# A change to a kernel

A Trainium2 kernel in raw Bass. Each change is traced through the code before it is run; then its result is given, and at the end why.

## The inputs

From the reference program:

~~~python
kernel_name = 'mk_gnn_resnorm_d4_gnn_r32_65c6c1'
~~~

The reference program's inputs, by name, type and shape:

~~~text
x: float32 [3125, 128]
src: int32 [53125]
dst: int32 [53125]
edge_attr_9: float32 [53125, 9]
edge_weight: float32 [53125]
L0_gnn_W_in: float32 [128, 128]
L0_gnn_b_in: float32 [128]
L0_gnn_Wq: float32 [128, 128]
L0_gnn_bq: float32 [128]
L0_gnn_Wk: float32 [128, 128]
L0_gnn_bk: float32 [128]
L0_gnn_Wv: float32 [128, 128]
L0_gnn_bv: float32 [128]
L2_gnn_W: float32 [128, 128]
L2_gnn_att_src: float32 [4, 32]
L2_gnn_att_dst: float32 [4, 32]
L2_gnn_bias: float32 [128]
L2_gnn_gamma: float32 [128]
L2_gnn_beta: float32 [128]
L3_gnn_w0: float32 [32, 1, 32]
L3_gnn_w1: float32 [32, 1, 32]
L3_gnn_w2: float32 [32, 1, 32]
L3_gnn_w3: float32 [32, 1, 32]
L3_gnn_w4: float32 [32, 1, 32]
~~~

## The kernel

This version passes the check below. Parts that the changes do not touch are left out, as marked.

~~~python
import numpy as np
import concourse.bass as bass
from concourse import mybir
from contextlib import ExitStack
F32 = mybir.dt.float32
I32 = mybir.dt.int32
BF16 = mybir.dt.bfloat16
ALU = mybir.AluOpType
ACT = mybir.ActivationFunctionType
AX = mybir.AxisListType.X
P = 128
N = 3125
E = 53125
D = 128
G = 4
GE = G * P
NG = 2 * -(-E // (2 * GE))
EP = NG * GE
TN = -(-N // P)
NC = TN * P
TW = TN + 1
NP = TW * P
TX = 28
# ... lines 24 to 28 left out
RING = 4
FIRST_FILLS, QUAD_FILLS = 4, 2
# ... lines 31 to 33 left out
S = 4
T = NG * G // S
R = P // S
class Stage:
# ... lines 38 to 47 left out
    def sb(self, name, shape, dtype=F32):
        return self.stack.enter_context(self.nc.sbuf_tensor(f"{self.name}_{name}", shape, dtype))
    def ps(self, name, shape):
        size = int(np.prod(shape[1:]))
        bank = self.stack.enter_context(self.nc.psum_tensor(f"{self.name}_{name}", [P, -(-size // 512) * 512], F32))
        dims = " ".join(f"d{k}" for k in range(1, len(shape)))
        sizes = {f"d{k}": shape[k] for k in range(2, len(shape))}
        return bank[0:shape[0], 0:size].rearrange(f"p ({dims}) -> p {dims}", **sizes)
    def sem(self, name):
        self.sems.append(self.nc.alloc_semaphore(name=f"{self.name}_{name}"))
        return self.sems[-1]
# ... lines 59 to 63 left out
def prepare(nc, d, c, zeros, fill):
    with Stage(nc, "prep") as s:
        names = ("cur", "prv", "src", "src_t", "dst_t", "before_t", "to_node", "from_node", "after", "grow", "trash_i")
        cur, prv, src, src_t, dst_t, before_t, to_node, from_node, after, grow, trash_i = (
            s.sb(name, [P, T * S], I32) for name in names)
# ... lines 69 to 81 left out
        loaded, zeroed, made, iotas, ones, chained, brk_ready, key_ready, stored = (
            s.sem(n) for n in ("loaded", "zeroed", "made", "iotas", "ones", "chained", "brk_ready", "key_ready",
# ... lines 84 to 87 left out
        def _(sp):
# ... lines 89 to 94 left out
            sp.dma_start(from_node[:], bc(d.stream_bases[0, :], 0, P)).then_inc(loaded, 16)
            for t in range(S):
                sp.dma_start(by_slot[t * R:(t + 1) * R, :], bc(d.slot_bases[t, :], 0, R)).then_inc(loaded, 16)
            sp.dma_start(borders[:], bc(d.borders, 0, R)).then_inc(loaded, 16)
# ... lines 99 to 111 left out
        def _(act):
# ... lines 113 to 115 left out
        def _(pool):
            nc.gpsimd.memset(c.ident[:], 1.0).then_inc(ones, 1)
# ... lines 118 to 130 left out
        def _(dve):
# ... lines 132 to 149 left out
            nc.vector.scalar_tensor_tensor(key[:], cur[:], float(NC), src[:], ALU.mult,
                                           ALU.add).then_inc(key_ready, 1)
# ... lines 152 to 177 left out
def node_tables(nc, c, s, loads, fix, w_row, stores, hidden=None, b_row=None, beside=None,
                clean=()):
    width, Q = w_row.shape[1], 4
    two, tiles = range(2), range(Q)
# ... lines 182 to 188 left out
    loaded, cleared, weights, chained, staged, transposed, xt_ready, hid, ht_ready, multiplied, rows_ready = (
        s.sem(n) for n in ("loaded", "cleared", "weights", "chained", "staged", "transposed", "xt_ready", "hid",
                           "ht_ready", "multiplied", "rows_ready"))
    stored = [s.sem(f"stored{b}") for b in two]
    cleaned = s.sem("cleaned")
# ... lines 194 to 196 left out
    def _(pool):
# ... lines 198 to 207 left out
    def _(sp):
# ... lines 209 to 226 left out
    def _(dve):
# ... lines 228 to 232 left out
        def stage(q, b):
            nc.vector.tensor_copy(xs[b][:], c.x[:, bass.ds(q * Q, Q), :]).then_inc(staged, 1)
        def out(q, i, b):
            dve.wait_ge(stored[b], (i + 1) * (16 * len(stores)))
            for t in tiles:
# ... lines 238 to 240 left out
                else:
                    nc.vector.tensor_tensor(rows[b][:, t, :], p_rows[t][:], b_row[:],
                                            ALU.add).then_inc(rows_ready, 1)
# ... lines 244 to 249 left out
        dve.sem_inc(cleared, 1)
        dve.wait_ge(loaded, 16 * len(loads))
        fix.finish(chain)
        dve.sem_inc(weights, 1)
        dve.sem_inc(rows_ready, Q)
        for b in two:
            dve.sem_inc(stored[b], 16 * len(stores))
# ... lines 257 to 259 left out
    def _(act):
        def quad(q, i, b):
            act.wait_ge(transposed, q + 2)
            nc.scalar.copy(xt[b][:], p_xt[b][:]).then_inc(xt_ready, 1)
            if hidden:
                act.wait_ge(hid, q + 1)
                nc.scalar.activation(ht[b][:], p_ht[b][:], ACT.Identity, bias=hidden[1][:]).then_inc(ht_ready, 1)
# ... lines 267 to 269 left out
    def _(pe):
        def transpose(q, b):
            pe.wait_ge(staged, q + 1)
            for t in tiles:
                last = nc.tensor.transpose(p_xt[b][:, t, :], xs[b][:, t, :], c.ident[:])
            last.then_inc(transposed, 1)
# ... lines 276 to 287 left out
        pe.sem_inc(transposed, 1)
# ... lines 289 to 293 left out
def attention_tables(nc, d, c, fill, fill_extra, filled):
    with Stage(nc, "qkv") as s:
# ... lines 296 to 305 left out
        def beside(sp, when, quad=None):
# ... lines 307 to 310 left out
            else:
                done = 2 * FIRST_FILLS + QUAD_FILLS * (TX // 4)
                fill(sp, done, TN - done)
                fill_extra(sp)
                sp.wait_ge(filled, 16 * (TN + 1))
        node_tables(nc, c, s, loads, Fix(lambda chain: None, finish), w_qkv,
                    [(d.q_rows, 0, D), (d.kv_rows, D, 3 * D)], (w_in, b_in), b_qkv, beside,
                    [c.acc[:], c.den[:]])
def gat_tables(nc, d, c):
    H, HD = 4, 32
    with Stage(nc, "gatw") as s:
        w = s.sb("w", [P, D])
        b0 = s.sb("b0", [P, 1])
        heads = s.sb("heads", [P, D + 2 * R])
        loads = [(w[:], d.W2)]
        for n, att in enumerate((d.att_src, d.att_dst)):
            for h in range(H):
                col = D + n * R + h
                loads.append((heads[h * HD:(h + 1) * HD, col:col + 1], att[h, :].rearrange("(p o) -> p o", o=1)))
        def clear(chain):
            chain(nc.vector.memset(b0[:], 0.0))
            chain(nc.vector.tensor_copy(heads[:, 0:D], c.ident[:]))
            chain(nc.vector.memset(heads[:, D:], 0.0))
        node_tables(nc, c, s, loads, Fix(clear, lambda chain: None), heads,
                    [(d.xw_rows, 0, D + R), (d.dst_rows, D + R, D + 2 * R)], (w, b0), clean=[c.acc[:], c.den[:]])
U = 32
TPW = D + 7 * U
def tensor_tables(nc, d, c):
    C0, C1 = (1 / 64) ** 0.5 / 10 ** 0.5, (3 / 96) ** 0.5 / 10 ** 0.5
    third = 3 ** -0.5
    scale = [C0, C1 * third, C1 * third, C0 * third, C1]
    with Stage(nc, "tpw") as s:
# ... lines 343 to 346 left out
        for i in range(3):
            comp = slice(U + i, P, 3)
# ... lines 349 to 352 left out
        def finish(chain):
            chain(nc.vector.tensor_scalar(w[:, 0:U], w[:, 0:U], scale[0], None, ALU.mult))
            chain(nc.vector.tensor_scalar(w[:, U:D].rearrange("p (w i) -> p i w", i=3), v2[:], scale[2], None,
                                          ALU.mult))
            chain(nc.vector.tensor_scalar(sU, sU, scale[1], None, ALU.mult))
            for n in range(2):
                chain(nc.vector.tensor_scalar(sV[:, n], sV[:, n], scale[3 + n], None, ALU.mult))
        node_tables(nc, c, s, loads, Fix(clear, finish), w, [(d.tp_rows, 0, TPW)], clean=[c.acc[:, 0:2, :]])
def pipeline(engine, slot, ahead, behind=0):
    assert behind <= RING
    first = 1
    last = (NG - ahead) // RING
    for g in range(-ahead, first * RING):
        slot(g // RING, g % RING)
    with engine.Fori(first, last) as turn:
        for place in range(RING):
            slot(turn, place)
    for g in range(last * RING, NG + behind):
        slot(g // RING, g % RING)
def later(turn, place, k):
    return turn + (place + k) // RING, (place + k) % RING
def read_bases(engine, bases, registers, g):
    engine.reg_load(registers, bases[0:1, bass.ds(g * G, G)])
    return [engine.snap(r, min_val=0, max_val=NC - 1) for r in registers]
def inside(turn, place):
    return not isinstance(turn, int) or 0 <= turn * RING + place < NG
def scatter_half(pool, d, c, g, half):
    b = g % RING
    if half == 0:
        if g >= RING:
            pool.wait_ge(c.scattered[b], g // RING * (G * 16))
            pool.sem_inc(c.landed, 1)
    for t in (2 * half, 2 * half + 1):
        pool.indirect_dma_start(d.A.rearrange("(n o) -> n o", o=1),
                                bass.IndirectOffsetOnAxis(ap=c.to[:, g * G + t:g * G + t + 1], axis=0),
                                c.add[:, g * G + t:g * G + t + 1], None).then_inc(c.scattered[b], 16)
def stream_softmax(nc, d, c, name, H, window, table, V0, scatter):
    dots = H == 8
    WD, TD, HD = window.shape[1], table.shape[1], D // H
    with Stage(nc, name) as s:
        ring, two, streams = range(RING), range(2), range(S)
# ... lines 394 to 398 left out
        pick_t = [s.sb(f"pick_t{b}", [P, S, P]) for b in two]
        gaps = [s.sb(f"gaps{b}", [P, P + 1]) for b in two]
        run = s.sb("run", [P, P])
        top = [s.sb(f"top{b}", [P, P]) for b in two]
        ends = s.sb("ends", [P, 2])
        step_up = s.sb("step_up", [P, 1])
        decay = [s.sb(f"decay{b}", [P, 1]) for b in ring]
        decay_s = s.sb("decay_s", [P, S])
        less = s.sb("less", [P, P])
        prob_t = s.sb("prob_t", [P, P])
        msg = [s.sb(f"msg{b}", [P, S, D]) for b in two]
        spread = s.sb("spread", [P, P])
        ref = s.sb("ref", [R, 3, S])
        late = s.sb("late", [R, 3, S])
        most = s.sb("most", [R, 3])
# ... lines 414 to 430 stand in the diff
        else:
            raw = [s.sb(f"raw{b}", [P, P]) for b in two]
            prob = [s.sb(f"prob{b}", [P, S, R]) for b in ring]
# ... lines 434 to 440 stand in the diff
            repeats = s.sb("repeats", [P, G])
            to_f = s.sb("to_f", [P, G])
            before = s.sb("before", [1, TN, NG])
            need_f = s.sb("need_f", [1, TN])
            keyed = [s.sem(f"keyed{b}") for b in ring]
            same_ready, chosen, added, targets, sums, needed = (s.sem(n) for n in (
                "same_ready", "chosen", "added", "targets", "sums", "needed"))
        ready = [s.sem(f"ready{b}") for b in ring]
        gathered = [s.sem(f"gathered{b}") for b in ring]
        brk_in = [s.sem(f"brk_in{k}") for k in two]
        (passed, began, gapped, awayed, picked, flipped, evacuated, expanded, multiplied, scored, turned, ran, topped,
         risen, rested, lowered, decayed, masked, exped, returned, copied, probs, messages, summed,
         done) = (s.sem(n) for n in (
             "passed", "began", "gapped", "awayed", "picked", "flipped", "evacuated", "expanded", "multiplied", "scored",
             "turned", "ran", "topped", "risen", "rested", "lowered", "decayed", "masked", "exped", "returned",
# ... lines 456 to 461 stand in the diff
        def waiting(engine):
            def wait(counter, turn, b, n=1, steps=1):
                engine.wait_ge(counter, turn * (RING * steps) + (b * steps + n))
            return wait
        def at_least(turn, b, n):
            return not isinstance(turn, int) or turn * RING + b >= n
        @block.sync
        def _(sp):
            def load(turn, b):
                g = turn * RING + b
                if not (isinstance(turn, int) and turn == 0):
                    sp.wait_ge(used, turn * RING + (b - RING + 1))
                for t, base in enumerate(read_bases(sp, c.stream_bases, base_regs, g)):
                    sp.dma_start(win[b][:, t, :], window[bass.ds(base, P), :]).then_inc(ready[b], 16)
                if scatter:
                    if not (isinstance(turn, int) and turn == 0):
                        sp.wait_ge(same_ready, turn * (RING * G) + (b - RING + 1) * G)
                    sp.dma_start(key_row[b][:], bc(d.key[bass.ds(g * GE, GE)], 0, P)).then_inc(keyed[b], 16)
            used = expanded if dots else turned
            base_regs = [sp.alloc_register(f"{name}_base{t}") for t in streams]
            for part, (a, z) in enumerate(((0, EARLY * P + 1), (EARLY * P + 1, T * P + 1))):
                for t in streams:
                    sp.dma_start(brk[t * R:(t + 1) * R, a:z], bc(d.brk[t * T * P + a:t * T * P + z], 0, R)).then_inc(
# ... lines 485 to 493 left out
        def _(pool):
            AHEAD = 3
            issued = 0
            for g in range(-AHEAD, NG):
                ahead, b = g + AHEAD, (g + AHEAD) % RING
                if ahead < NG:
                    if ahead >= RING:
                        pool.wait_ge(messages, ahead - RING + 1)
                    pool.sem_inc(passed, 1)
                    for t in streams:
                        pool.indirect_dma_start(
                            gat[b][:, t, :], None, table,
                            bass.IndirectOffsetOnAxis(ap=c.index[:, ahead * S + t:ahead * S + t + 1],
                                                      axis=0)).then_inc(gathered[b], 16)
                while scatter and g >= 0 and issued * NG < (g + 1) * 2 * BESIDE_GATHERS:
                    part, half = issued // 2, issued % 2
                    if half == 0:
                        pool.wait_ge(targets, part + 1)
                        pool.wait_ge(sums, part + 1)
# ... lines 513 to 515 left out
        def _(act):
            wait = waiting(act)
            def one_hots(turn, b):
                g = turn * RING + b
                if at_least(turn, b, 1):
                    wait(picked, turn, b, 0)
                for t in streams:
                    nc.scalar.activation(away[:, t, :], c.iota[:], ACT.Abs,
                                         bias=c.back[:, bass.ds(g * S + t, 1)]).then_inc(awayed, 1)
            def one_hots_end(turn, b):
                wait(awayed, turn, b, S, S)
                if at_least(turn, b, RING):
                    wait(summed, turn, b, 1 - RING)
                nc.scalar.activation(pick[b][:], away[:], ACT.Relu, scale=-1.0, bias=1.0).then_inc(picked, 1)
            def across(turn, b):
                wait(flipped, turn, b)
                if at_least(turn, b, 2):
                    wait(expanded if dots else turned, turn, b, -1)
                nc.scalar.copy(pick_t[b % 2][:], p_pick[:]).then_inc(evacuated, 1)
            def given_back(turn, b):
                wait(returned, turn, b)
# ... lines 537 to 548 stand in the diff
                                                scale=c.count[:, bass.ds((turn * RING + b) * S + t, 1)])
                last.then_inc(probs, 1)
            def fetch(turn, b):
                wait(turned, turn, b)
                if at_least(turn, b, 2):
                    wait(scored, turn, b, -1)
                nc.scalar.copy(raw[b % 2][:], p_score[:]).then_inc(fetched, 1)
# ... lines 556 to 565 stand in the diff
                    wait(returned, turn, b, 0)
                nc.scalar.activation(prob_t[:], less[:], ACT.Exp).then_inc(exped, 1)
            def gap(turn, b):
# ... lines 569 to 575 stand in the diff
                    if stage and inside(*later(turn, b, k)):
# ... lines 577 to 583 stand in the diff
        def _(dve):
            wait = waiting(dve)
            def repeated(turn, b):
                dve.wait_ge(keyed[b], (turn + 1) * 16)
                if at_least(turn, b, 1):
                    wait(added, turn, b, 0)
                g = turn * RING + b
                for t in range(G):
                    nc.vector.scalar_tensor_tensor(
                        same[t][:], key_row[b][:, 0:(t + 1) * P], c.key[:, bass.ds(g * G + t, 1)],
                        earlier[:, (G - 1 - t) * P:], ALU.is_equal, ALU.mult,
                        accum_out=repeats[:, t:t + 1]).then_inc(same_ready, 1)
            def choose(turn, b):
                wait(same_ready, turn, b, G, G)
                nc.vector.scalar_tensor_tensor(to_f[:], repeats[:], 1.0, c.cell[:, bass.ds((turn * RING + b) * G, G)],
                                               ALU.is_equal, ALU.mult).then_inc(chosen, 1)
            def target(turn, b):
                wait(chosen, turn, b)
                own = bass.ds((turn * RING + b) * G, G)
# ... lines 603 to 609 stand in the diff
                wait(expanded, turn, b)
                nc.vector.tensor_tensor(prod[:], p_exp[:], gat[b][:, :, 0:D], ALU.mult).then_inc(multiplied, 1)
            def scores(turn, b):
                wait(multiplied, turn, b)
                nc.vector.tensor_reduce(score[b % 2][:, :, 0:H], prod[:].rearrange("p t (d h) -> p t h d", h=H), AX,
                                        ALU.add).then_inc(scored, 1)
            def leak(turn, b):
                wait(fetched, turn, b)
                if at_least(turn, b, 1):
                    wait(lowered, turn, b, 0)
                nc.vector.scalar_tensor_tensor(score[:], raw[b % 2][:], 0.2, raw[b % 2][:], ALU.mult,
                                               ALU.max).then_inc(scored, 1)
            def maximum_so_far(turn, b):
                wait(turned if dots else scored, turn, b)
                wait(gapped, turn, b)
                nc.vector.tensor_tensor_scan(run[:], gaps[b % 2][:, 0:P],
                                             p_score[:] if dots else score[:], top[(b + 1) % 2][:, P - 1:P],
                                             ALU.add, ALU.max).then_inc(ran, 1)
            def maximum(turn, b):
                wait(ran, turn, b)
                nc.vector.tensor_tensor_scan(top[b % 2][:, ::-1],
                                             gaps[b % 2][:, P:0:-1], run[:, ::-1], -MASK, ALU.add, ALU.max).then_inc(topped, 1)
            def rise(turn, b):
                wait(topped, turn, b)
                if at_least(turn, b, 1):
                    wait(decayed, turn, b, 0)
                nc.vector.tensor_scalar(step_up[:], top[b % 2][:, 0:1], top[(b + 1) % 2][:, P - 1:P], 0.0,
                                        ALU.subtract, ALU.max).then_inc(risen, 1)
            def first_top(turn, b):
                if at_least(turn, b, 1):
                    wait(rested, turn, b, 0)
                nc.vector.scalar_tensor_tensor(ends[:, 0:1], top[b % 2][:, 0:1],
                                               c.first[:, bass.ds(turn * RING + b, 1)], ends[:, 0:1],
                                               ALU.add, ALU.max).then_inc(rested, 1)
            def lower(turn, b):
                wait(topped, turn, b)
                if at_least(turn, b, 1):
                    wait(exped, turn, b, 0)
                nc.vector.tensor_tensor(less[:], p_score[:] if dots else score[:], top[b % 2][:],
                                        ALU.subtract).then_inc(lowered, 1)
            def message(turn, b):
                if at_least(turn, b, 2):
                    wait(summed, turn, b, -1)
                values = gat[b][:, :, V0:V0 + D].rearrange(pattern, h=H)
                out = msg[b % 2][:].rearrange(pattern, h=H)
                if dots:
                    wait(copied, turn, b)
                    chance = bc(p_prob[:, :, 0:H], 2, HD)
                else:
                    wait(probs, turn, b)
                    chance = bc(prob[b][:, :, 0:H], 3, HD)
                nc.vector.tensor_tensor(out, values, chance, ALU.mult).then_inc(messages, 1)
            bases = []
            def find_bases(turn, b):
                bases[:] = read_bases(dve, c.stream_bases, base_regs, turn * RING + b)
            def accumulate(turn, b):
# ... lines 666 to 680 stand in the diff
                                                   ALU.add).then_inc(done, 1)
            if dots:
                order = [(1, product), (1, scores), (0, message), (-1, find_bases), (-1, accumulate),
                         (1, total_weight if scatter else None), (2, repeated if scatter else None),
                         (1, maximum_so_far), (2, choose if scatter else None), (1, maximum),
                         (2, target if scatter else None), (1, lower), (1, rise), (1, first_top)]
            else:
                order = [(1, leak), (1, maximum_so_far), (1, maximum), (1, lower), (1, rise), (1, first_top),
                         (0, message), (-1, find_bases), (-1, accumulate)]
            def slot(turn, b):
                for k, stage in order:
                    if stage and inside(*later(turn, b, k)):
                        stage(*later(turn, b, k))
            base_regs = [dve.alloc_register(f"{name}_base{t}") for t in streams]
            heads = c.fold[:, 0:H]
            if dots:
# ... lines 697 to 702 left out
            if dots:
                for b in two:
                    nc.vector.memset(score[b][:], 0.0).then_inc(began, 1)
            if scatter:
# ... lines 707 to 709 left out
            if scatter:
# ... lines 711 to 713 left out
                nc.vector.tensor_reduce(need_f[:], before[:], AX, ALU.add).then_inc(needed, 1)
                dve.wait_ge(needed, 2)
                nc.vector.tensor_copy(c.need[:], need_f[:]).then_inc(needed, 1)
            pipeline(dve, slot, 2, 1)
# ... lines 718 to 723 left out
            if scatter:
                dve.wait_ge(needed, 3)
            dve.wait_ge(topped, NG)
            dve.wait_ge(rested, NG)
            chain(nc.vector.tensor_copy(ends[:, 1:2], top[(NG - 1) % 2][:, P - 1:P]))
            dve.wait_ge(joined, 1)
            p_first, p_last = (p_ends[:, :, k] for k in two)
            chain(nc.vector.tensor_tensor(ref[:], bc(p_first, 1, 3), c.starts_at[:], ALU.add))
            chain(nc.vector.tensor_tensor(late[:], bc(p_last, 1, 3), c.ends_at[:], ALU.add))
            chain(nc.vector.tensor_tensor(ref[:], ref[:], late[:], ALU.max))
            chain(nc.vector.tensor_reduce(most[:], ref[:], AX, ALU.max))
            chain(nc.vector.tensor_tensor(ref[:], ref[:], bc(most[:], 2, S), ALU.subtract))
# ... lines 736 to 742 stand in the diff
                at = [c.acc[:, t, bass.ds(borders[i + 1], 1)] for t in streams]
                own = c.den[:, bass.ds(borders[i + 1], 1)]
                chain(*[nc.vector.tensor_tensor(at[t], at[t], p_factor[:, i, t:t + 1], ALU.mult) for t in streams],
                      nc.vector.tensor_tensor(own, own, p_own[:, i:i + 1], ALU.mult))
        @block.tensor
        def _(pe):
            wait = waiting(pe)
            def flip(turn, b):
                wait(picked, turn, b)
                if at_least(turn, b, 1):
                    wait(evacuated, turn, b, 0)
                for t in streams:
                    last = nc.tensor.transpose(p_pick[:, t, :], pick[b][:, t, :], c.ident[:])
                last.then_inc(flipped, 1)
            def expand(turn, b):
                pe.wait_ge(ready[b], (turn + 1) * (S * 16))
                wait(evacuated, turn, b)
                if at_least(turn, b, 1):
                    wait(multiplied, turn, b, 0)
                for t in streams:
                    last = nc.tensor.matmul(p_exp[:, t, :], pick_t[b % 2][:, t, :], win[b][:, t, :], start=True,
                                            stop=True)
                last.then_inc(expanded, 1)
            def turn_scores(turn, b):
                wait(scored, turn, b)
                if at_least(turn, b, 1):
                    wait(lowered, turn, b, 0)
                nc.tensor.matmul(p_score[:], score[b % 2][:].rearrange("p s r -> p (s r)"), c.ident[:], start=True,
                                 stop=True).then_inc(turned, 1)
            def sum_scores(turn, b):
                pe.wait_ge(ready[b], (turn + 1) * (S * 16))
                wait(evacuated, turn, b)
                pe.wait_ge(gathered[b], (turn + 1) * (S * 16))
                if at_least(turn, b, 1):
                    wait(fetched, turn, b, 0)
                for t in streams:
                    nc.tensor.matmul(p_score[t * R:(t + 1) * R, :], gat[b][:, t, D:D + R], c.ident[:], start=True,
                                     stop=False)
                for t in streams:
                    last = nc.tensor.matmul(p_score[t * R:(t + 1) * R, :], win[b][:, t, :], pick_t[b % 2][:, t, :],
                                            start=False, stop=True)
# ... lines 784 to 794 stand in the diff
            def give_back(turn, b):
                wait(exped, turn, b)
                if at_least(turn, b, 1):
# ... lines 798 to 816 stand in the diff
                         (1, give_back)]
            else:
                order = [(2, sum_scores), (3, flip), (1, give_back), (0, sum_up)]
            def slot(turn, b):
                for k, stage in order:
                    if stage and inside(*later(turn, b, k)):
                        stage(*later(turn, b, k))
            pe.wait_ge(began, STARTS)
            pipeline(pe, slot, 3)
            pe.wait_ge(chained, 1)
            pe.wait_ge(lowered, NG)
            for t in streams:
                last = nc.tensor.matmul(p_ends[:, t, :], c.ident[:, t * R:(t + 1) * R], ends[:], start=True, stop=True)
            last.then_inc(joined, 1)
            pe.wait_ge(given, 1)
            nc.tensor.matmul(p_factor, spread[0:R, :], factor[:], start=True, stop=True)
            for t in streams:
                last = nc.tensor.matmul(p_own[t * R:(t + 1) * R, :], c.ident[0:R, 0:R], factor[:, :, t], start=True,
                                        stop=True)
            last.then_inc(joined, 1)
def finish_layer(nc, d, c, name, copies=2, divide=None, inner=None, out=None, scatters=()):
    with Stage(nc, name) as s:
        y = s.sb("y", [P, TN, D])
        square = s.sb("square", [P, D])
        sums = s.sb("sums", [P, TN])
# ... lines 842 to 846 left out
        BANKS = 3
        p_y = [s.ps(f"p_y{k}", [P, 4, P]) for k in range(BANKS)]
        p_den = [s.ps(f"p_den{k}", [P, 4, R]) for k in range(BANKS)]
        loaded, chained, flipped, taken, meaned, squared, asked, rooted, shifted, ended, stored = (
            s.sem(n) for n in ("loaded", "chained", "flipped", "taken", "meaned", "squared", "asked", "rooted",
# ... lines 852 to 857 left out
        def _(sp):
# ... lines 859 to 869 left out
        def _(pool):
# ... lines 871 to 873 left out
            if inner:
                pool.wait_ge(loaded, 48)
                nc.gpsimd.tensor_tensor(x_beta[:], x, bc(rows[:, 2, :], 1, TN), ALU.add).then_inc(shifted, 1)
        @block.tensor
        def _(pe):
            for q, (a, z) in enumerate(quads):
                if q >= BANKS:
                    pe.wait_ge(taken, q - BANKS + 1)
                if divide:
                    for t in range(a, z):
                        nc.tensor.matmul(p_den[q % BANKS][:, t - a, 0:divide[1]], c.den[:, t * P:(t + 1) * P],
                                         c.fold[:, 0:divide[1]], start=True, stop=True)
                for t in range(a, z):
                    for k in range(copies):
                        last = nc.tensor.matmul(p_y[q % BANKS][:, t - a, :], c.acc[:, k, t * P:(t + 1) * P],
                                                c.ident[:], start=k == 0, stop=k == copies - 1)
                last.then_inc(flipped, 1)
        @block.scalar
        def _(act):
# ... lines 893 to 903 left out
        def _(dve):
# ... lines 905 to 910 left out
            def mean(a, z):
                nc.vector.tensor_scalar(less_mean[:, a:z], sums[:, a:z], -1.0 / D, None, ALU.mult).then_inc(meaned, 1)
            def deviation(n):
                dve.wait_ge(squared, (n + 1) * TN)
                nc.vector.tensor_scalar(var[:], var[:], 1.0 / D, EPS, ALU.mult, ALU.add).then_inc(asked, 1)
                dve.wait_ge(rooted, n + 1)
                chain(nc.vector.reciprocal(std[:], std[:]))
            if divide:
                epsilon, heads, pattern = divide
                den = s.sb("den", [P, 4, heads])
            if inner:
                dve.wait_ge(loaded, 48)
            for q, (a, z) in enumerate(quads):
                dve.wait_ge(flipped, q + 1)
                bank, size = p_y[q % BANKS], z - a
                if divide:
                    every = p_den[q % BANKS][:, 0:size, 0:heads]
                    chain(nc.vector.tensor_scalar(den[:, 0:size, :], every, epsilon, 1.0e-30, ALU.add, ALU.max))
                    chain(nc.vector.reciprocal(den[:, 0:size, :], den[:, 0:size, :]))
                    order = "p t d h" if pattern == "(d h)" else "p t h d"
                    by_head = f"p t {pattern} -> {order}"
                    chain(nc.vector.tensor_tensor(
                        y[:, a:z, :].rearrange(by_head, h=heads), bank[:, 0:size, :].rearrange(by_head, h=heads),
                        bc(den[:, 0:size, :], 2 if pattern == "(d h)" else 3, D // heads), ALU.mult))
                made = y[:, a:z, :] if divide else bank[:, 0:size, :]
                chain(*[nc.vector.scalar_tensor_tensor(
                    y[:, t, :], made[:, t - a, :], 1.0, rows[:, 0, :] if inner else x[:, t, :], ALU.mult, ALU.add,
                    accum_out=sums[:, t:t + 1]) for t in range(a, z)])
                dve.sem_inc(taken, 1)
                mean(a, z)
            dve.wait_ge(meaned, len(quads))
            if inner:
                deviation(0)
                dve.wait_ge(shifted, 1)
                for a, z in quads:
                    chain(*[nc.vector.scalar_tensor_tensor(
                        y[:, t, :], y[:, t, :], less_mean[:, t:t + 1], rows[:, 1, :], ALU.add, ALU.mult)
# ... lines 948 to 958 left out
def propagate(nc, d, c, scatters):
    SLOTS, KEEP = 3, 6
    TAIL, HALF, EXTRA = TN - 1, P // 2, TN
    order = list(range(12)) + [TAIL] + list(range(12, TAIL))
# ... lines 963 to 970 left out
    with Stage(nc, "prop") as s:
        kept = [s.sb(f"kept{k}", [P, NC])[:] for k in range(KEEP - 2)] + [c.acc[:, 3, 0:NC], c.den[:, 0:NC]]
# ... lines 973 to 982 left out
        x_flipped, x01_ready, h_ready, evacuated, block_done, flipped, tail_in = (
            s.sem(n) for n in ("x_flipped", "x01_ready", "h_ready", "evacuated", "block_done", "flipped", "tail_in"))
        x_stored, h_crossed, extra_in, gathered, folded, added, scattered = (
            s.sem(n) for n in ("x_stored", "h_crossed", "extra_in", "gathered", "folded", "added", "scattered"))
        kept_in = [s.sem(f"kept_in{k}") for k in range(KEEP)]
        landed = [s.sem(f"landed{k}") for k in range(SLOTS)]
        used = [s.sem(f"used{k}") for k in range(SLOTS)]
# ... lines 990 to 992 left out
        SOON = len(quads) - 3
        back = list(range(SOON, len(quads))) + list(range(SOON))
# ... lines 995 to 998 left out
        def _(sp):
            def load_kept(k):
                sp.dma_start(kept[k], A[k]).then_inc(kept_in[k], 16)
# ... lines 1002 to 1008 left out
            def load_ring(i, k):
                slot, turn = (k - KEEP) % SLOTS, (k - KEEP) // SLOTS
                sp.wait_ge(used[slot], i * turns + (turn + 1))
                sp.dma_start(ring[slot][:], A[k]).then_inc(landed[slot], 16)
            sp.dma_start(d.x_rows.rearrange("(t p) f -> p t f", p=P), c.x[:, 0:TN, :]).then_inc(x_stored, 16)
            for k in range(SLOTS):
                sp.sem_inc(used[k], 1)
# ... lines 1016 to 1036 left out
        def _(pool):
# ... lines 1038 to 1041 left out
            pool.indirect_dma_start(h_cross[:], None, d.x_rows,
                                    bass.IndirectOffsetOnAxis(ap=c.crossing[:], axis=0)).then_inc(h_crossed, 16)
            for g in range(NG - RING, NG):
                pool.wait_ge(c.scattered[g % RING], (g // RING + 1) * (G * 16))
                pool.sem_inc(c.landed, 1)
# ... lines 1047 to 1051 left out
            pool.wait_ge(added, len(pieces))
# ... lines 1053 to 1057 left out
        def _(pe):
            def flip_back(i, q):
# ... lines 1060 to 1067 left out
                for t in range(a, z):
                    last = nc.tensor.transpose(p_t[:, t - a, :], ht[:, t * P:(t + 1) * P], c.ident[:])
                last.then_inc(flipped, 1)
            def tail_block(i):
                pe.wait_ge(tail_in, 48 if isinstance(i, int) else 96)
                pe.wait_ge(h_ready, i * len(quads) + len(quads))
                for n, (a, z) in enumerate(chunks):
                    own = slice(n % 2 * HALF, (n % 2 + 1) * HALF)
                    at = n // 2 * CH
                    nc.tensor.matmul(p_chunk[n], h[own, TAIL, :], tail[own, at:at + z - a], start=False, stop=False)
            def row_block(i, k, ends):
# ... lines 1079 to 1081 left out
                else:
                    slot, turn = (k - KEEP) % SLOTS, (k - KEEP) // SLOTS
                    pe.wait_ge(landed[slot], (i * turns + (turn + 1)) * 16)
# ... lines 1085 to 1087 left out
                for n, (a, z) in enumerate(chunks):
                    if k == 0:
                        pe.wait_ge(evacuated, i * len(chunks) + (n + 1))
                    last = nc.tensor.matmul(p_chunk[n], h[:, k, :], rows[:, a:z], start=k == 0, stop=ends)
                    if k == 0 and n in (1, 3, 5):
                        flip_back(i, SOON + n // 2)
                    if ends:
                        last.then_inc(block_done, 1)
                        if n >= 3:
                            flip_back(i, n - 3)
                if k >= KEEP and not ends:
                    last.then_inc(used[slot], 1)
                elif ends:
                    pe.wait_ge(block_done, (i + 1) * len(chunks))
                    pe.sem_inc(used[slot], 1)
            for a, z in quads:
                for t in range(a, z):
                    last = nc.tensor.transpose(p_h[:, t * P:(t + 1) * P], c.x[:, t, :], c.ident[:])
                last.then_inc(x_flipped, 1)
# ... lines 1107 to 1112 left out
            for n, ((a, z), (b, e)) in enumerate(zip(chunks, pieces)):
                if n:
                    pe.wait_ge(added, n)
# ... lines 1116 to 1118 left out
            pe.wait_ge(added, len(pieces))
# ... lines 1120 to 1128 left out
        def _(dve):
            def evacuate(i, n):
                a, z = chunks[n]
                dve.wait_ge(block_done, i * len(chunks) + (n + 1))
                if z == N:
                    own = slice(TAIL * P, N)
                    nc.vector.scalar_tensor_tensor(ht[:, TAIL * P + HALF:N + HALF], p_chunk[n][:, TAIL * P - a:N - a],
                                                   1.0 - ALPHA, x01[:, own], ALU.mult, ALU.add)
                nc.vector.scalar_tensor_tensor(ht[:, a:z], p_chunk[n], 1.0 - ALPHA, x01[:, a:z], ALU.mult,
                                               ALU.add).then_inc(evacuated, 1)
# ... lines 1139 to 1147 left out
            dve.sem_inc(evacuated, len(chunks))
            dve.wait_ge(gathered, 32)
            for n, (a, z) in enumerate(pieces):
                dve.wait_ge(folded, n + 1)
                nc.vector.tensor_tensor(whole[:, a:z], whole[:, a:z], p_fold[0:NG, 0:z - a], ALU.add).then_inc(added, 1)
# ... lines 1153 to 1157 left out
        def _(act):
            for a, z in quads[0:SOON]:
                nc.scalar.copy(h[:, a:z, :], c.x[:, a:z, :]).then_inc(h_ready, 1)
            with act.Fori(0, STEPS) as i:
                for n, q in enumerate(back):
                    a, z = quads[q]
                    act.wait_ge(flipped, i * len(quads) + (n + 1))
                    nc.scalar.copy(h[:, a:z, :], p_t[:, 0:z - a, :]).then_inc(h_ready, 1)
def tensor_edges(nc, d, c):
    a, b6, c6 = 10 ** -0.5, 30 ** -0.5, 2 * 30 ** -0.5
    with Stage(nc, "tp") as s:
        ring, two = range(RING), range(2)
# ... lines 1170 to 1177 left out
        attr_in, passed, chained, awayed, picked, messages, summed, done = (
            s.sem(n) for n in ("attr_in", "passed", "chained", "awayed", "picked", "messages", "summed", "done"))
        gathered = [s.sem(f"gathered{b}") for b in ring]
        block = s.block()
        @block.sync
        def _(sp):
# ... lines 1184 to 1186 left out
        def _(pool):
            for g in range(NG):
                b = g % RING
                if g >= RING:
                    pool.wait_ge(messages, (g - RING + 1) * 6)
                pool.sem_inc(passed, 1)
# ... lines 1193 to 1198 left out
        def _(act):
            def slot(turn, b):
# ... lines 1201 to 1204 left out
                for t in range(G):
                    nc.scalar.activation(away[:, t * P:(t + 1) * P], c.iota[:], ACT.Abs,
                                         bias=c.back[:, bass.ds(g * G + t, 1)]).then_inc(awayed, 1)
                act.wait_ge(awayed, (g + 1) * G)
                if not (isinstance(turn, int) and turn == 0):
                    act.wait_ge(summed, turn * RING + (b - RING + 1))
                nc.scalar.activation(pick[b][:], away[:].rearrange("p (t e) -> p t e", t=G), ACT.Relu,
                                     scale=-1.0, bias=1.0).then_inc(picked, 1)
# ... lines 1213 to 1215 left out
        def _(dve):
# ... lines 1217 to 1221 left out
            def message(turn, b):
# ... lines 1223 to 1227 left out
                nc.vector.tensor_tensor(o[:, :, 0, :], row[:, :, 0:D], bc(y[:, :, 0], 2, D),
                                        ALU.mult).then_inc(messages, 1)
                nc.vector.tensor_tensor(o[:, :, 1, U:].rearrange("p t (w k) -> p t w k", k=3),
                                        bc(row[:, :, D:D + U], 3, 3), bc(y[:, :, 1:4], 2, U),
                                        ALU.mult).then_inc(messages, 1)
                nc.vector.tensor_tensor(o[:, :, 1:4, 0:U],
                                        row[:, :, D + U:D + 4 * U].rearrange("p t (j w) -> p t j w", j=3),
                                        bc(y[:, :, 1:4], 3, U), ALU.mult).then_inc(messages, 1)
                for j in range(3):
                    v = row[:, :, D + (4 + j) * U:D + (5 + j) * U]
                    nc.vector.tensor_tensor(o[:, :, 2 + j, U:].rearrange("p t (w k) -> p t w k", k=3),
                                            bc(v, 3, 3), bc(m[:, :, j, :], 2, U),
                                            ALU.mult).then_inc(messages, 1)
            def accumulate(turn, b):
                g = turn * RING + b
                bases = read_bases(dve, c.stream_bases, base_regs, g)
                dve.wait_ge(summed, g + 1)
                for t in range(S):
                    if t > 1:
                        dve.wait_ge(done, g * S + (t - 1))
                    elif t == 0 and not (isinstance(g, int) and g == 0):
                        dve.wait_ge(done, g * S)
                    at = c.acc[:, t % 2, bass.ds(bases[t], P)]
                    nc.vector.tensor_tensor(at, at, p_sum[b % 2][:, t, :], ALU.add).then_inc(done, 1)
            def slot(turn, b):
# ... lines 1253 to 1267 left out
        def _(pe):
            def slot(turn, b):
                g = turn * RING + b
                pe.wait_ge(picked, g + 1)
                pe.wait_ge(messages, (g + 1) * 6)
                if not (isinstance(g, int) and g < 2):
                    pe.wait_ge(done, turn * (RING * G) + (b - 1) * G)
                for t in range(G):
                    for k in range(5):
                        last = nc.tensor.matmul(p_sum[b % 2][:, t, :], msg[b % 2][:, t, k, :], pick[b][:, t, :],
                                                start=k == 0, stop=k == 4)
                last.then_inc(summed, 1)
# ... lines 1280 to 1288 left out
        self.stream_bases = args["stream_bases"]
# ... lines 1290 to 1293 left out
        self.after = args["after"]
# ... lines 1295 to 1313 left out
def build(nc, args, out):
# ... lines 1315 to 1326 left out
    with Stage(nc, "all") as s:
# ... lines 1328 to 1330 left out
        c.back = s.sb("back", [P, T * S])
        c.stream_bases = s.sb("stream_bases", [1, T * S], I32)
        c.den = s.sb("den", [P, NP])
# ... lines 1334 to 1344 left out
        c.ident = s.sb("ident", [P, P])
# ... lines 1346 to 1350 left out
        def start():
            with Stage(nc, "start") as first:
                zeros = first.sb("zeros", [P, NC])
                filled = first.sem("filled")
# ... lines 1355 to 1364 left out
        with Stage(nc, "matrix") as matrix:
            c.to, c.add = matrix.sb("to", [P, NG * G], I32), matrix.sb("add", [P, NG * G])
            c.scattered = [matrix.sem(f"scattered{b}") for b in range(RING)]
            c.landed = matrix.sem("landed")
# ... lines 1369 to 1390 left out
    after = np.concatenate([dst[1:], np.full(1, NC, np.int32)])
# ... lines 1392 to 1422 left out
~~~

## The check

Each version is built for the chip and then run in the instruction-level simulator with its race detector on. The run must end, and the outputs must be finite and agree with the reference within bounds. A version can fail by a data race, a semaphore race, a deadlock, NaN or inf, wrong values, a read of memory that it has not written, or a refusal by the build. The simulator fills memory that was never written with NaN and refuses most reads of bytes that still belong to an earlier tile.

## Change 1, to the kernel above

~~~diff
--- before.py
+++ after.py
@@ -414,17 +414,19 @@
         factor = s.sb("factor", [R, 3, S])
         p_pick = s.ps("p_pick", [P, S, P])
         p_score = s.ps("p_score", [P, P])
-        p_back = s.ps("p_back", [P, P + S])
+        p_given = s.ps("p_back", [P, P + S + 3 * G])
+        p_back = p_given[:, 0:P + S]
         p_prob, p_alpha = p_back[:, 0:P].rearrange("p (s r) -> p s r", s=S), p_back[:, P:P + S]
         p_sum = [s.ps(f"p_sum{b}", [P, S, P]) for b in two]
-        p_more = [s.ps(f"p_den{b}", [P, P + 3 * G]) for b in two]
-        p_den = [p_more[b][:, 0:P] for b in two]
+        p_den = [s.ps(f"p_den{b}", [P, P]) for b in two]
         p_ends = p_score[0:R, 0:2 * S].rearrange("p (s k) -> p s k", s=S)
         p_factor = p_pick[:].rearrange("p s e -> p (s e)")[:, 0:3 * S].rearrange("p (i s) -> p i s", i=3)
         p_own = p_pick[:].rearrange("p s e -> p (s e)")[:, 4 * S:4 * S + 3]
         if dots:
             p_exp = s.ps("p_exp", [P, S, D])
             prod = s.sb("prod", [P, S, D])
+            faded = s.sb("faded", [P, P])
+            faded_ready, denned = s.sem("faded_ready"), s.sem("denned")
             score = [s.sb(f"score{b}", [P, S, R]) for b in two]
             back = [s.sb(f"back{b}", [P, P + S]) for b in two]
             prob = [back[b][:, 0:P].rearrange("p (s r) -> p s r", s=S) for b in two]
@@ -434,7 +436,7 @@
             alpha = [s.sb(f"alpha{b}", [P, S]) for b in ring]
             score = s.sb("score", [P, P])
         if scatter:
-            p_add = [p_more[b][:, P:].rearrange("p (t k) -> p t k", t=G) for b in two]
+            p_add = p_given[:, P + S:].rearrange("p (t k) -> p t k", t=G)
             key_row = [s.sb(f"key_row{b}", [P, GE]) for b in ring]
             earlier = s.sb("earlier", [P, GE])
             same = [s.sb(f"same{t}", [P, (t + 1) * P], BF16) for t in range(G)]
@@ -456,6 +458,7 @@
              "copied", "probs", "messages", "summed", "done"))
         joined, asked, given, chained, fetched = (s.sem(n) for n in ("joined", "asked", "given", "chained", "fetched"))
         EARLY = 8
+        DONE = S if dots else 2 * S
         STARTS = 3 + (2 if dots else 0) + (2 if scatter else 0)
         pattern = "p t (d h) -> p t d h" if dots else "p t (h d) -> p t h d"
         block = s.block()
@@ -537,12 +540,12 @@
                 if dots:
                     if at_least(turn, b, 2):
                         wait(summed, turn, b, -1)
-                        wait(done, turn, b, -3 * S, 2 * S)
-                    nc.scalar.copy(back[b % 2][:], p_back[:]).then_inc(copied, 1)
+                        wait(done, turn, b, -DONE, DONE)
+                    nc.scalar.copy(back[b % 2][:], p_back).then_inc(copied, 1)
                     return
                 if at_least(turn, b, RING):
                     wait(summed, turn, b, 1 - RING)
-                    wait(done, turn, b, (1 - RING) * 2 * S, 2 * S)
+                    wait(done, turn, b, (1 - RING) * DONE, DONE)
                 nc.scalar.copy(alpha[b][:], p_alpha).then_inc(copied, 1)
                 for t in streams:
                     last = nc.scalar.activation(prob[b][:, t, :], p_prob[:, t, :], ACT.Identity,
@@ -556,10 +559,26 @@
             def decays(turn, b):
                 wait(risen, turn, b)
                 if at_least(turn, b, RING):
-                    wait(done, turn, b, (1 - RING) * 2 * S, 2 * S)
+                    wait(done, turn, b, (1 - RING) * DONE, DONE)
                 nc.scalar.activation(decay[b][:], step_up[:], ACT.Exp, scale=-1.0).then_inc(decayed, 1)
                 wait(decayed, turn, b)
                 nc.scalar.activation(decay_s[:], c.of_stream[:], ACT.Identity, scale=decay[b][:]).then_inc(masked, 1)
+            kept_at = [[], []]
+            def find_kept(turn, b):
+                kept_at[b % 2][:] = read_bases(act, c.stream_bases, kept_regs[b % 2], turn * RING + b)
+            def fade(turn, b):
+                if at_least(turn, b, 1):
+                    wait(denned, turn, b, 0, S)
+                wait(decayed, turn, b)
+                for t in streams:
+                    own = slice(t * R, (t + 1) * R)
+                    nc.scalar.activation(faded[own, :], c.den[own, bass.ds(kept_at[b % 2][t], P)], ACT.Identity,
+                                         scale=decay[b][own, :]).then_inc(faded_ready, 1)
+            def keep(turn, b):
+                wait(summed, turn, b)
+                for t in streams:
+                    own = slice(t * R, (t + 1) * R)
+                    nc.scalar.copy(c.den[own, bass.ds(kept_at[b % 2][t], P)], p_den[b % 2][own, :]).then_inc(denned, 1)
             def exponentials(turn, b):
                 wait(lowered, turn, b)
                 if at_least(turn, b, 1):
@@ -569,7 +588,9 @@
                 if at_least(turn, b, 2):
                     wait(topped, turn, b, -1)
                 nc.scalar.copy(gaps[b % 2][:], brk[:, bass.ds((turn * RING + b) * P, P + 1)]).then_inc(gapped, 1)
-            order = [(0, given_back), (2, gap), (2, across), (3, one_hots), (3, one_hots_end),
+            kept_regs = [[act.alloc_register(f"{name}_kept{k}_{t}") for t in streams] for k in two] if dots else []
+            order = [(-1, keep if dots else None), (0, find_kept if dots else None), (0, fade if dots else None),
+                     (0, given_back), (2, gap), (2, across), (3, one_hots), (3, one_hots_end),
                      (2, None if dots else fetch), (1, decays), (1, exponentials)]
             def slot(turn, b):
                 for k, stage in order:
@@ -577,7 +598,7 @@
                         stage(*later(turn, b, k))
             for part in two:
                 act.wait_ge(brk_in[part], S * 16)
-            pipeline(act, slot, 3)
+            pipeline(act, slot, 3, 1 if dots else 0)
             act.wait_ge(asked, 1)
             nc.scalar.activation(factor[:], ref[:], ACT.Exp).then_inc(given, 1)
         @block.vector
@@ -603,7 +624,7 @@
                 nc.vector.tensor_tensor(c.to[:, own], to_f[:], c.trash[:, own], ALU.add).then_inc(targets, 1)
             def total_weight(turn, b):
                 wait(added, turn, b)
-                nc.vector.tensor_reduce(c.add[:, bass.ds((turn * RING + b) * G, G)], p_add[b % 2], AX,
+                nc.vector.tensor_reduce(c.add[:, bass.ds((turn * RING + b) * G, G)], p_add, AX,
                                         ALU.add).then_inc(sums, 1)
             def product(turn, b):
                 dve.wait_ge(gathered[b], (turn + 1) * (S * 16))
@@ -666,15 +687,13 @@
                 wait(copied, turn, b)
                 wait(summed, turn, b)
                 kept = back[b % 2][:, P:P + S] if dots else alpha[b][:]
-                if scatter and inside(*later(turn, b, 2)):
-                    wait(added, *later(turn, b, 2))
                 if at_least(turn, b, 1):
-                    wait(done, turn, b, 0, 2 * S)
+                    wait(done, turn, b, 0, DONE)
                 for t in streams:
                     at = c.acc[:, t, bass.ds(bases[t], P)]
                     nc.vector.scalar_tensor_tensor(at, at, kept[:, t:t + 1], p_sum[b % 2][:, t, :], ALU.mult,
                                                    ALU.add).then_inc(done, 1)
-                for t in streams:
+                for t in streams if not dots else ():
                     own = slice(t * R, (t + 1) * R)
                     at = c.den[own, bass.ds(bases[t], P)]
                     nc.vector.scalar_tensor_tensor(at, at, decay[b][own, :], p_den[b % 2][own, :], ALU.mult,
@@ -736,7 +755,9 @@
             chain(nc.vector.tensor_tensor(ref[:], ref[:], c.unlike[:], ALU.mult))
             dve.sem_inc(asked, 1)
             dve.wait_ge(joined, 2)
-            dve.wait_ge(done, NG * 2 * S)
+            dve.wait_ge(done, NG * DONE)
+            if dots:
+                dve.wait_ge(denned, NG * S)
             dve.reg_load(base_regs, c.stream_bases[0:1, 0:S])
             borders = [dve.snap(r, min_val=0, max_val=NC - 1) for r in base_regs]
             for i in range(3):
@@ -784,11 +805,14 @@
                 last.then_inc(turned, 1)
             def add_weights(turn, b):
                 wait(same_ready, turn, b, G, G)
+                if at_least(turn, b, 1):
+                    wait(sums, turn, b, 0)
                 if at_least(turn, b, 2):
-                    wait(sums, turn, b, -1)
+                    wait(copied, turn, b, -1)
+                    wait(messages, turn, b, -1)
                 for t in range(G):
                     for u in range(t, G):
-                        last = nc.tensor.matmul(p_add[b % 2][:, t, :], same[u][:, t * P:(t + 1) * P],
+                        last = nc.tensor.matmul(p_add[:, t, :], same[u][:, t * P:(t + 1) * P],
                                                 c.w_parts[:, bass.ds((turn * RING + b) * G + u, 1), :],
                                                 start=u == t, stop=u == G - 1)
                 last.then_inc(added, 1)
@@ -798,19 +822,22 @@
                     wait(copied, turn, b, 0)
                     wait(messages if dots else probs, turn, b, 0)
                 wait(masked, turn, b)
-                nc.tensor.transpose(p_back[:, 0:P], prob_t[:], c.ident[:])
+                nc.tensor.transpose(p_given[:, 0:P], prob_t[:], c.ident[:])
                 nc.tensor.matmul(p_alpha, spread[:], decay_s[:], start=True, stop=True).then_inc(returned, 1)
             def sum_up(turn, b):
                 wait(messages, turn, b)
                 if at_least(turn, b, 2):
-                    wait(done, turn, b, -2 * S, 2 * S)
-                if scatter:
-                    wait(sums, turn, b)
+                    wait(done, turn, b, -DONE, DONE)
+                    if dots:
+                        wait(denned, turn, b, -S, S)
                 for t in streams:
                     nc.tensor.matmul(p_sum[b % 2][:, t, :], msg[b % 2][:, t, :], pick[b][:, t, :], start=True, stop=True)
                 for t in streams:
                     last = nc.tensor.matmul(p_den[b % 2][t * R:(t + 1) * R, :], prob[b % len(prob)][:, t, :], pick[b][:, t, :],
-                                            start=True, stop=True)
+                                            start=True, stop=not dots)
+                if dots:
+                    wait(faded_ready, turn, b, S, S)
+                    last = nc.tensor.matmul(p_den[b % 2], c.ident[:], faded[:], start=False, stop=True)
                 last.then_inc(summed, 1)
             if dots:
                 order = [(1, turn_scores), (2, expand), (0, sum_up), (2, add_weights if scatter else None), (3, flip),
~~~

### Trace

1. Hunks in order.
 - p_back becomes a 144-column bank `p_given` (columns 0:132 `p_back`, 132:144 for p_add). p_den gets its own banks. `faded`, `faded_ready` and `denned` are new.
 - p_add goes from two copies to one, in `p_given`.
 - `DONE` is S when dots, else 2S.
 - given_back and decays waits are rescaled by DONE.
 - ACT gains find_kept, fade and keep, plus register sets `kept_regs`. Its pipeline gets behind=1.
 - total_weight reads the single p_add.
 - accumulate drops the `added` wait and, for dots, the den update.
 - The tail waits on `denned`.
 - add_weights gains waits on copied and messages, and its wait on sums goes from -1 to 0.
 - give_back writes through `p_given`.
 - sum_up drops the `sums` wait, gains `denned` and `faded_ready`, and adds a matmul with start=False.

2. Space and shapes. 144 fp32 columns are 576 bytes of a 2 KiB bank. For dots the banks are p_pick 1, p_score 1, p_given 1, p_sum 2, p_den 2, p_exp 1, which is 8 of 8. `faded` adds 512 bytes per partition. `copy(back[b % 2][:], p_back)` is 132 columns on both sides.

3. Does the start=False matmul add to the right data? Four matmuls with start=True write quadrants t*32, each clearing and then setting its own quadrant of p_den. The Trainium skill's PSUM page says clearing is per bank and quadrant, so they do not disturb each other. The last matmul covers all 128 partitions and the same 128 columns, so every bit is set and it accumulates `ident.T @ faded`. The value is prob·pick + decay·den, as before. All four slices of `faded` are written each trip.

4. Counts, NG = 104, S = 4. fade(g) waits denned ≥ 4g, meaning keep(g-1) is complete; that also frees `faded` from matmul g-1. sum_up(g) waits faded_ready ≥ 4g+4, and denned ≥ 4(g-1), meaning keep(g-2) has read p_den[b%2]. given_back(g) waits done ≥ 4(g-1), accumulate g-2 complete; the old -3S of 2S gave the acc half of that same trip. The tail waits denned ≥ 416, and behind=1 gives slot 104, which runs keep(103).

5. Can `p_given` be touched by two engines? PE slot g-1 runs add_weights(g+1) and later give_back(g). add_weights(g+1) waits sums ≥ g+1, copied ≥ g and messages ≥ g, so total_weight(g), the ACT copy of g-1 and message(g-1) have ended. The next give_back follows on PE. total_weight(g) sits in DVE slot g-1 behind message(g-1), which waits copied(g-1), hence after give_back(g-1). So the bank has one user through the middle trips.

6. Last trip: add_weights(104) does not exist, so what orders give_back(103) after total_weight(103)? give_back waits exped(103), which waits lowered(103). lower(103) follows total_weight(103) on the in-order DVE and waits topped, produced after it. Start: add_weights(1) waits sums ≥ 1, then give_back(0) follows. The bank is ordered at both ends.

7. Deadlock. ACT slot g begins with keep(g-1), waiting summed(g-1). PE slot g-1 gives it after turn_scores(g), expand(g+1), messages(g-1) and faded_ready(g-1). These need DVE slot g-1's product and scores, and ACT slot g-1's across(g+1), fade(g-1) and given_back(g-1), all earlier. given_back(g-1) needs give_back(g-1) of PE slot g-2. add_weights(g+1) needs total_weight(g) and repeated(g+1), both in DVE slot g-1 before anything that needs later PE work: maximum_so_far(g) needs only turn_scores(g), already issued. First trips: add_weights(0) is in PE slot -2 and total_weight(0) in DVE slot -1. No cycle appears.

8. Decay reuse: decays(g) overwrites decay[b] last read by fade(g-4). keep(g-4), earlier on ACT, waited summed(g-4), which followed faded_ready(g-4). Closed.

9. Do the bases used by keep belong to its trip? `kept_at[b % 2][:] = read_bases(...)` fills a Python list at trace time with snapped values. Before the loop, slot 3 runs find_kept(0,3) into kept_at[1]. The Fori body is traced once. Its place 0 runs keep(turn-1, 3) and takes kept_at[1], the objects made for g=3 outside the loop. Place 1 fills kept_at[1] for g=5 and place 3 for g=4·turn+3, but those objects reach only later instructions in the trace, never place 0 of the same body.

10. So the result depends on whether such an object follows its register. `read_bases` returns `engine.snap(r, ...)`. In Bass a value built straight from a register goes stale when the register is rewritten, and snap is the way to make it a value. That reads as a value fixed at the snap. Place 0 at turn 2 then runs keep for g=7 with g=3's bases. The same happens for g = 11, 15, up to 95. The rest of the code never carries a snapped base over a back edge: accumulate and find_bases stand in the same slot.

11. Effect: for those trips p_den is written over g=3's window of c.den, the true window misses its update, and an older window is overwritten. The offsets remain in range and the values finite. All accesses are on ACT with denned waits, so no race results. Denominators come out wrong for many nodes. Were snap only a reference to kept_regs, the register would hold g-1's load and the result would be right; the two register sets suggest that intent.

12. Remaining: fade and keep use partition slices at 32t with matching scale partitions, and ACT may read PSUM and write SBUF. The non-dots path keeps DONE = 2S and stop=True.

13. Weighing: banks, counts and ordering close. The loop-carried snapped bases are the one unclosed place, certain on every schedule if snap freezes the value. The forecast is finite wrong values, with real doubt over snap.

Verdict before the run: it gives wrong values (chance of passing: 47 in 100).

### Result

The version produced NaN or inf.

~~~text
NonfiniteError: dt.float32@fin0_y_set:[[3200, 128], [1, 128]]_acted has 12416 nonfinite elements, 75.78125%
~~~

## Trying a fix

Steps 9 to 11 found it. 12416 is 97 × 128: 97 whole rows of one `fin0_y` tile. Frozen g = 3 bases leave zero denominators there; reciprocals near 1e30 likely overflow in left-out lines. `keep` must read its own trip's bases within its slot.

~~~diff
--- before.py
+++ after.py
@@ -576,4 +576,5 @@
                                          scale=decay[b][own, :]).then_inc(faded_ready, 1)
             def keep(turn, b):
+                find_kept(turn, b)
                 wait(summed, turn, b)
                 for t in streams:
~~~

`keep` now loads and snaps the bases of its own trip, so no snapped value crosses the back edge; `fade` still uses the bases that `find_kept` read in the same slot. No semaphore count and no memory total changes. The new cost is four more register loads and snaps per ACT slot, so register pressure is the main risk, beside a second fault hidden in a later stage. The other orderings of the trace hold. Chance of passing: 87 in 100.

The patched version passed the check.

The pass confirms that bases read in `keep`'s own slot suffice; it does not prove that whole rows failed, which the message's count only suggests, nor the path from the printed reciprocal to an overflow, which rests on left-out lines, and the patched version was not run on a chip. The patch cures the fault, adds no wait and keeps the whole change. It gives up reading each trip's bases once: `find_kept` now runs for `fade` and again for `keep`. No other printed slot uses a base snapped in an earlier one.

## Why change 1 failed

A snapped register is a value fixed where it is snapped, and the `Fori` body is traced once, so `keep` in place 0 used the bases of trip 3 on every turn. Before the change `accumulate` updated `c.den` on DVE with bases that `find_bases` had read in the same slot, so no base crossed the back edge. A chip would store to the same wrong columns (not run).

The trace in hindsight. Steps 9 and 10 found the cause. Step 11 went wrong: "The offsets remain in range and the values finite." It followed the store's address but not the data stored, nor its reader. Step 13 carried the same error into its forecast of finite wrong values. 53125/3125 is 17 edges per node, so a stream's 128 edges move on by only about 7.5 nodes a trip, and a stored window is mostly zeros for nodes not yet visited.

The printed `epsilon, 1.0e-30, ALU.add, ALU.max` followed by `nc.vector.reciprocal(den...)` shows that the reciprocal of an emptied denominator can reach 1e30, and the names `square` and `squared` suggest a square after it. That made overflow worth forecasting, though the unprinted `epsilon` decides whether it must happen.

The verdict's 47 for passing also gave too much room to a live register, although step 10 had already read snap as fixing the value. The trips 7 to 95 hold on a recount, and the patched version passed with the banks, `DONE` and the `denned` waits unchanged.

To carry over. When a value snapped from a register in one slot of a rolled loop is used in a later slot, check the first places of the body for a value made before the loop. Then follow what a misplaced store leaves behind into whatever reads it, here a reciprocal.
